# A change to a kernel

A Trainium2 kernel in raw Bass. Each change is traced through the code before it is run; then its result is given, and at the end why.

## The inputs

The reference program's inputs, by name, type and shape:

~~~text
L0_attn_x: float32 [32, 256, 128]
L0_attn_Wq: float32 [128, 128]
L0_attn_bq: float32 [128]
L0_attn_Wk: float32 [128, 128]
L0_attn_bk: float32 [128]
L0_attn_Wv: float32 [128, 128]
L0_attn_bv: float32 [128]
L0_attn_Wo: float32 [128, 128]
L0_attn_bo: float32 [128]
L0_attn_g: float32 [16]
L0_attn_Wg1: float32 [64, 128]
L0_attn_bg1: float32 [64]
L0_attn_Wg2: float32 [16, 64]
L0_attn_bg2: float32 [16]
L0_ffn_gate_w: float32 [128, 4]
L0_ffn_gate_b: float32 [4]
L0_ffn_dp_w1: float32 [128, 64]
L0_ffn_dp_b1: float32 [64]
L0_ffn_dp_w2: float32 [64, 1]
L0_ffn_dp_b2: float32 [1]
L0_ffn_ew1: float32 [4, 128, 256]
L0_ffn_eb1: float32 [4, 256]
L0_ffn_ew2: float32 [4, 256, 128]
L0_ffn_eb2: float32 [4, 128]
L0_c: float32 [32, 128]
L0_wmod: float32 [128, 768]
L1_attn_Wq: float32 [128, 128]
L1_attn_Wkv: float32 [128, 256]
L1_attn_Wo: float32 [128, 128]
L1_ffn_Wg: float32 [128, 8]
L1_ffn_bg: float32 [8]
L1_ffn_W1: float32 [8, 128, 512]
L1_ffn_b1: float32 [8, 512]
L1_ffn_W2: float32 [8, 512, 128]
L1_ffn_b2: float32 [8, 128]
L1_c: float32 [32, 128]
L1_wmod: float32 [128, 768]
~~~

## The kernel

This version passes the check below. Parts that the changes do not touch are left out, as marked.

~~~python
from contextlib import ExitStack
import concourse.bass as bass
from concourse import mybir
F32 = mybir.dt.float32
F16 = mybir.dt.float16
BF16 = mybir.dt.bfloat16
I32 = mybir.dt.int32
ALU = mybir.AluOpType
ACT = mybir.ActivationFunctionType
AX = mybir.AxisListType
B, T, D = 32, 256, 128
P = 128
TT = T // P
NT = B * TT
H, DH = 16, 8
HG = 4
NJ = H // HG
HID = 64
E0, F0 = 4, 2
E1, F1 = 8, 4
GT = 4
# ... lines 22 to 24 left out
SCALE = DH ** -0.5
NEG = -1e30
MSHIFT = 256.0
WSCALE = 16.0
CH = 8
# ... lines 30 to 36 stand in the diff
K_CUTS = [(math.log(math.exp(0.5 + 1.5 * (c - 1.0) / 3.0) - 1.0), op)
          for c, op in ((1.5, ALU.is_ge), (2.5, ALU.is_gt), (3.5, ALU.is_ge))]
SA, CA, GA, SB, CB, GB = range(6)
NX = [HID, E0 + HID, 0, E1]
NMOD = [(0, SA, CA), (0, SB, CB), (1, SA, CA), (1, SB, CB)]
def program(nc, a, out):
    ctx = ExitStack()
    with ctx:
        def sb(name, shape, dt=F32):
            return ctx.enter_context(nc.sbuf_tensor(name, shape, dt))
        def pb(name, shape, dt=F32):
            return ctx.enter_context(nc.psum_tensor(name, shape, dt))
# ... lines 49 to 57 stand in the diff
        wo = [sb(f"wo{l}", [P, D]) for l in range(2)]
        bqkv = sb("bqkv", [P, 3 * D])
        bo = sb("bo", [P, D])
# ... lines 61 to 64 left out
        wg2 = sb("wg2", [HID, H])
        bg2 = sb("bg2", [B, H])
        gst = sb("gst", [B, H])
        shared = sb("shared", [P, 2 * E1 * F1 * P])
        w16 = [sb("w16_0", [P, 2 * E0 * F0 * P])[:].bitcast(F16).rearrange("p (w r n) -> p w r n", w=2, r=2),
# ... lines 70 to 78 stand in the diff
        tri = sb("tri", [P, P], F16)
        ones16 = sb("ones16", [P, P], F16)
# ... lines 81 to 93 stand in the diff
        tops = [sb(f"top{k}", [P, QN, E1]) for k in range(2)]
        second = sb("second", [P, QN, 1])
        nblk = sb("nblk", [P, E1])
        nblki = sb("nblki", [P, E1], I32)
        blast = sb("blast", [P, E1])
        bexp = sb("bexp", [P, NBLK])
# ... lines 100 to 107 stand in the diff
        ident = sb("ident", [P, P])
        ident16 = sb("ident16", [P, P], F16)
# ... lines 110 to 116 left out
        free = pt[:].rearrange("p a b c -> p (a b c)")
# ... lines 118 to 128 left out
        hcur = sb("hcur", [P, 2, T])
# ... lines 130 to 132 left out
        rt1 = rt[:].rearrange("p n e -> p (n e)")[:, 0:QN * E1].rearrange("p (n e) -> p n e", e=E1)
        rank1 = rank[:].rearrange("p n e -> p (n e)")[:, 0:QN * E1].rearrange("p (n e) -> p n e", e=E1)
        rm = sb("rm", [P, NT, 1])
        kt = sb("kt", [P, NT, 1])
        ha = sb("ha", [P, T])
        qkv = sb("qkv", [P, 3, TT, D])
        qk = qkv[:, 0:2]
        sq = sb("sq", [P, 2, TT, D])
# ... lines 141 to 149 stand in the diff
        oT = sb("oT", [P, NJ, T])
        rs = sb("rs", [P, TT * H, 1])
        an = sb("an", [P, TT * H, DH])
        aT = sb("aT", [P, T])
        ao = sb("ao", [P, TT, D])
        mx = sb("mx", [P, TT, NJ, HG])
        GTOK = GT * P
        h16 = hT[:].bitcast(F16).rearrange("p (r n) -> p r n", r=2)
        hid = free.bitcast(F16).rearrange("p (e f r n) -> p e f r n", e=2, f=4, r=2)
# ... lines 159 to 165 stand in the diff
        cT3 = sb("cT3", [3 * E0, 2, GT * P], BF16)
        pick = [sb("pick0", [3 * E0, E0, P], BF16)]
# ... lines 168 to 175 stand in the diff
        M = pb("M", [P, 2, 512])
        bank = [SP[0][:, 0, :], SP[0][:, 1, :], SP[1][:, 0, :], SP[1][:, 1, :],
                OP[:, 0, :], OP[:, 1, :], M[:, 0, :], M[:, 1, :]]
# ... lines 179 to 187 stand in the diff
        row_out, row_in, gate_out, gate_in = sem("row_out"), sem("row_in"), sem("gate_out"), sem("gate_in")
        y_out = sem("y_out")
# ... lines 190 to 193 left out
        def sems(kind, n, names):
            return {k: sem(f"{kind}{n}_{k}") for k in names.split()}
        norm_s = [sems("norm", 0, "z zT h hT x xin gelu gmm gsum"),
                  sems("norm", 1, "z zT h hT x xin gelu rexp wload0 wload1 whi wlo"),
                  sems("norm", 2, "z zT h hT"),
                  sems("norm", 3, "z zT h x xin wload0 wload1 whi wlo")]
        att_s = [sems("att", l, "h proj qkv sT sE score exp pv o oT an aT aE wo wr x vs " + own)
# ... lines 201 to 207 stand in the diff
            eng.drain().then_inc(phase_end, 1)
            eng.wait_ge(phase_end, ENGINES * n)
        LOADS = [(wqkv[0], "wqkv0"), (wqkv[1], "wqkv1"), (wo[0], "wo0"), (wo[1], "wo1"),
# ... lines 211 to 213 left out
                 (b2[0], "b2_0"), (oT[0:2].rearrange("p j t -> p (j t)"), "b2r_1")]
# ... lines 215 to 217 left out
        CHUNKS = 4
# ... lines 219 to 223 left out
        def _(sp):
            for dst, name in CONDS:
                sp.dma_start(dst[:, :], a[name]).then_inc(c_in, 16)
            for dst, name in MODS:
                sp.dma_start(dst[:, :], a[name]).then_inc(mod_in, 16)
            xd = a["x"].rearrange("b (t p) d -> p (b t) d", p=P)
            for i in range(8):
                sp.dma_start(x_sb[:, i * 8:i * 8 + 8, :], xd[:, i * 8:i * 8 + 8, :]).then_inc(x_in[i], 16)
            sp.wait_ge(g_fin, 1)
            for n in range(4):
                sp.dma_start(g_dram[n], graw[:, n, :]).then_inc(row_out, 16)
            def spread(n):
                sp.wait_ge(row_out, 64)
# ... lines 237 to 239 left out
            sp.wait_ge(gl_fin, 1)
            sp.dma_start(gate_dram, gs[:]).then_inc(gate_out, 16)
            sp.wait_ge(gate_out, 16)
# ... lines 243 to 246 left out
            for n in range(1, 4):
                spread(n)
                if n != 2:
                    l = n // 2
                    for c in range(CHUNKS):
                        if c >= 2:
                            sp.wait_ge(norm_s[n]["wlo"], c - 1)
# ... lines 254 to 289 stand in the diff
            one_s = ones[:, 0:1].to_broadcast([P, T])
            pool.memset(ident[:], 0.0)
# ... lines 292 to 294 left out
            pool.affine_select(out=ident[:], in_=ident[:], compare_op=ALU.not_equal, fill=1.0,
                               base=0, pattern=[[-1, P]], channel_multiplier=1)
            pool.affine_select(out=maskQ[:], in_=maskQ[:], compare_op=ALU.is_ge, fill=NEG,
                               base=0, pattern=[[-1, P]], channel_multiplier=1)
            pool.drain()
            pool.tensor_copy(ident16[:], ident[:])
# ... lines 301 to 303 left out
            pool.memset(ones16[:], 1.0)
            pool.memset(minus[:], -1.0)
# ... lines 306 to 315 stand in the diff
                               base=-1, pattern=[[1, P]], channel_multiplier=-1)
            pool.drain().then_inc(rt_s["blank"], 1)
# ... lines 318 to 353 stand in the diff
                    pool.wait_ge(s["h"], b + 1)
                    if n % 2:
                        pool.tensor_tensor(h16[:, 1, bass.ts(b, T)], hcur[:, par, :], h16[:, 0, bass.ts(b, T)],
                                           ALU.subtract).then_inc(s["hT"], 1)
                    else:
                        pool.tensor_tensor(hT[:, bass.ts(b, T)], hcur[:, par, :], one_s[:, 0:T],
                                           ALU.mult).then_inc(s["hT"], 1)
# ... lines 361 to 363 left out
            def weight_low(n):
                s, l = norm_s[n], n // 2
                for c in range(CHUNKS):
                    pool.wait_ge(s["whi"], c + 1)
                    pool.tensor_tensor(weight_part(l, c, 1), stage(l, c), weight_part(l, c, 0),
                                       ALU.subtract).then_inc(s["wlo"], 1)
            def attention(l):
                s = att_s[l]
                def fetch(b, first=False):
                    if not first:
                        pool.wait_ge(s["proj"], 2 * b)
                    pool.tensor_tensor(ha[:], hT[:, bass.ts(b, T)], one_s[:, 0:T], ALU.mult).then_inc(s["h"], 1)
# ... lines 376 to 395 left out
                def select(b, u):
                    pool.wait_ge(s["exp"], CH * b + u + 1)
                    pool.tensor_tensor(spare[:, u:u + 1], ones[:], ones[:], ALU.mult)
                    for i in range(2):
                        diag = pt[:, u % 4, i, :].rearrange("p (k q) -> p k q", k=2)[:, :, 0:P]
                        last = pool.affine_select(out=diag, in_=diag, compare_op=ALU.is_ge, fill=0.0, base=0,
                                                  pattern=[[0, 2], [1, P]], channel_multiplier=-1)
# ... lines 403 to 433 left out
            def experts(l, E):
# ... lines 435 to 440 left out
                def one(g, par, nxt=True, first=False):
                    if nxt:
                        current(g + 1, 1 - par, first)
                    for e in range(1, E):
                        pool.wait_ge(s["term"], E * g + e + 1)
                        pool.tensor_tensor(acc[:, par, :], acc[:, par, :], term[:, e % 2, :],
                                           ALU.add).then_inc(s["acc"], 1)
# ... lines 448 to 467 left out
            pool.memset(st[:], 0.0)
            pool.memset(vs[:], 0.0)
            pool.drain()
            pool.memset(vs[:, :, :, :, DH:DH + 1], 1.0)
            pool.memset(st[:, 1, :, 3, 0:1], MSHIFT)
# ... lines 473 to 481 stand in the diff
        @block.scalar
        def _(act):
# ... lines 484 to 486 left out
            for dst, name in LOADS:
                act.dma_start(dst[:] if name != "b2r_1" else dst, a[name]).then_inc(w_in, 16)
            act.wait_ge(w_in, 16 * len(LOADS))
            def norm(n):
                s, (l, sh, sc) = norm_s[n], NMOD[n]
                def mod(b, par, first=False):
                    act.wait_ge(s["zT"], b + 1)
                    if not first:
                        act.wait_ge(s["hT"], b - 1)
# ... lines 496 to 521 left out
            act.activation(gs[:], gst[:], ACT.Exp, scale=-1.0)
            act.drain().then_inc(gl_exp, 1)
# ... lines 524 to 531 stand in the diff
                def prep(b, par, which=(0, 1)):
                    n = 3 if l else 2
                    for i, dst in enumerate([qsT[:, par], ksT[:, par]]):
# ... lines 535 to 537 left out
                        act.activation(dst.rearrange("p j t -> p (j t)"),
                                       M[:, i, :].bitcast(F16), ACT.Copy).then_inc(s["sE"], 1)
                def prep_again(b, par):
                    if l:
                        act.wait_ge(s["sT"], 3 * b + 3)
                        for half in range(2):
                            cols = slice(half * 512, half * 512 + 512)
                            act.activation(qsT[:, par].rearrange("p j t -> p (j t)")[:, cols],
                                           M[:, 0, :].bitcast(F16)[:, cols], ACT.Copy).then_inc(s["sE"], 1)
                def tail_o(b, i, first=False):
                    act.wait_ge(s["pv"], CH * b + 4 * i + 4)
                    if i == 0 and not first:
                        act.wait_ge(s["oT"], 2 * b)
                    act.activation(oT[:].rearrange("p j t -> p (j t)")[:, i * 512:i * 512 + 512],
                                   OP[:, i, :], ACT.Copy).then_inc(s["o"], 1)
                def tail_a(b):
                    act.wait_ge(s["aT"], b + 1)
                    act.activation(aT[:], OP[:, 1, 0:T], ACT.Copy).then_inc(s["aE"], 1)
# ... lines 556 to 590 left out
            def weight_high(n, c):
                s, l = norm_s[n], n // 2
                act.wait_ge(s[f"wload{c % 2}"], 16 * (c // 2 + 1))
                act.activation(weight_part(l, c, 0), stage(l, c), ACT.Copy, scale=WSCALE)
                act.drain()
                act.activation(stage(l, c), stage(l, c), ACT.Copy, scale=WSCALE).then_inc(s["whi"], 1)
# ... lines 597 to 603 left out
            def norm_rows():
                s, r, (l, sh, sc) = norm_s[3], rt_s, NMOD[3]
                for b in range(B + 3):
                    if b < B:
                        act.wait_ge(s["zT"], b + 1)
                        if b >= 2:
                            act.wait_ge(r["lo"], b - 1)
                            act.wait_ge(s["x"], b - 1)
                            act.wait_ge(r["bk"], b - 1)
                        for dst in (hh[:, b % 2, 0, :], hcur[:, b % 2, :]):
                            last = act.activation(dst, bank[b % 2][:, 0:T], ACT.Identity,
# ... lines 615 to 628 stand in the diff
            def blocks():
                k = blk_s
                for g in range(NBLK):
                    e = act.value_load(bexpi[0:1, g:g + 1], min_val=0, max_val=E1 - 1)
                    for f in range(F1):
                        act.wait_ge(k["hid"], F1 * g + f + 1)
                        if f == 0 and g >= 2:
                            act.wait_ge(k["y"], g - 1)
                        if g:
                            act.wait_ge(k["lo"], F1 * (g - 1) + f + 1)
                        bias = b1[1][:, bass.ds(e * F1 + f, 1)]
                        act.activation(hid1[:, g % 2, f, 0, :], bank[f], ACT.Relu, bias=bias, scale=1.0 / WSCALE)
                        act.activation(relu[:, f, :], bank[f], ACT.Relu, bias=bias,
                                       scale=1.0 / WSCALE).then_inc(k["relu"], 1)
            def experts(l, E, F):
                s = exp_s[l]
                def one(g, par, first=False):
                    for e in range(E):
                        for f in range(F):
                            k = e * F + f
                            act.wait_ge(s["hid"], E * F * g + k + 1)
                            if f == 0 and not (first and par == 0 and e < 2):
                                act.wait_ge(s["y"], E * g + e - 1)
                            if not (first and par == 0 and k < 4):
                                act.wait_ge(s["lo"], E * F * g + k - 3)
                            act.activation(hid[:, e % 2, f, 0, :], bank[k % 4], ACT.Relu,
                                           bias=b1[l][:, k:k + 1], scale=1.0 / WSCALE)
                            act.activation(relu[:, k % 4, :], bank[k % 4], ACT.Relu,
                                           bias=b1[l][:, k:k + 1], scale=1.0 / WSCALE).then_inc(s["relu"], 1)
# ... lines 658 to 660 left out
                        act.activation(crow[:, e % 2, :], bank[6], ACT.Copy).then_inc(s["rowE"], 1)
# ... lines 662 to 682 left out
        def _(dve):
            def first_stats(chunks):
                for i in chunks:
                    dve.wait_ge(x_in[i], 16)
                    for k in range(8):
# ... lines 688 to 697 stand in the diff
            b2w = oT[0:2].rearrange("p j t -> p (j t)")
            dve.tensor_scalar(b2w, b2w, WSCALE, None, ALU.mult)
# ... lines 700 to 702 left out
            dve.scalar_tensor_tensor(b2r[:], b2r[:], ident[0:2, 1:2], b2w, ALU.mult, ALU.subtract)
# ... lines 704 to 824 left out
            def attention(l):
# ... lines 826 to 860 left out
                def prep_split(b, first=False):
# ... lines 862 to 873 left out
                    for w in range(2):
                        src = heads[:, w * TT * H:(w + 1) * TT * H, :]
                        lo = st[:, 0, :, 1:4:2, :] if w == 0 else st[:, 1, :, 2:4, :]
# ... lines 877 to 882 left out
                def prep_max(b, k):
                    dve.wait_ge(s["mfill"], 12 * b + k + 1)
                    jj, g = k // 4, k % 4
                    to = mx[:, 1, 2 * jj:2 * jj + 2, g:g + 1] if k < 8 else mx[:, 0, :, g:g + 1]
# ... lines 887 to 904 left out
                def tail_x(b, first=False):
# ... lines 906 to 918 left out
                    xs = x_sb[:, bass.ts(b, TT), :]
# ... lines 920 to 975 left out
                tile_stats(NT - TT, TT)
            def norm_rows():
# ... lines 978 to 987 stand in the diff
                            dve.wait_ge(s["zT"], b - 1)
                        for t in range(TT):
# ... lines 990 to 995 stand in the diff
                                          bank[2 + b % 2][:, 0:TT * E1].rearrange("p (t x) -> p t x", t=TT),
                                          bx[3][:].unsqueeze(1).to_broadcast([P, TT, E1]), ALU.add).then_inc(s["xin"], 1)
                    if b >= QB + 1 and (b - 1) % QB == 0:
                        choose((b - 1) // QB - 1)
                    if b >= QB + 3 and (b - 3) % QB == 0:
                        place((b - 3) // QB - 1)
                table()
            def choose(q):
# ... lines 1004 to 1007 left out
                beats, at = [], 0
# ... lines 1009 to 1022 left out
                if q:
                    dve.wait_ge(r["pos"], q)
# ... lines 1025 to 1028 left out
                dve.drain().then_inc(r["sel"], 1)
# ... lines 1030 to 1035 left out
                dve.tensor_tensor(second[:], second[:], rm[:, 0:QN], ALU.subtract).then_inc(r["m2"], 1)
            def place(q):
                r = rt_s
                at = slice(QN * q, QN * (q + 1))
                base = base_e[:].unsqueeze(1).to_broadcast([P, QN, E1])
                dve.wait_ge(r["pos"], q + 1)
                dve.tensor_tensor(rank1, bank[4][:, 0:QN * E1].rearrange("p (n e) -> p n e", e=E1), base, ALU.add)
                dve.drain()
                for k in range(2):
                    dve.tensor_tensor(rt1, rank1, tops[k][:], ALU.mult)
                    dve.drain()
                    dve.tensor_reduce(rm[:, 0:QN], rt1, AX.X, ALU.add)
                    dve.drain()
# ... lines 1049 to 1065 stand in the diff
                dve.tensor_copy(seen16[:], seen[:])
                dve.drain().then_inc(r["count"], 1)
                dve.wait_ge(r["counts"], 1)
                dve.tensor_scalar(nblki[:], bank[4][:, 0:E1], float(BLK - 1), None, ALU.add)
                dve.drain()
                dve.tensor_scalar(nblki[:], nblki[:], BLK.bit_length() - 1, None, ALU.logical_shift_right)
# ... lines 1072 to 1093 left out
                dve.scalar_tensor_tensor(browi[:], bsum[:], float(BLK), bexp[:], ALU.mult, ALU.add)
                dve.drain().then_inc(r["table"], 1)
            def blocks():
                k = blk_s
                def take(g):
                    dve.wait_ge(k["xT"], g + 1)
                    if g >= 2:
# ... lines 1101 to 1127 stand in the diff
                    if g:
                        leave(g - 1)
                    low(g, 2)
                    if g + 1 < NBLK:
# ... lines 1132 to 1153 stand in the diff
                if l == 0:
                    for k, (cut, op) in enumerate(K_CUTS):
                        dst = kt if k == 0 else rm
                        dve.tensor_scalar(dst[:], zdp[:], dpb2[:, 0:1], cut, ALU.add, op)
                        dve.drain()
                        if k:
                            dve.tensor_tensor(kt[:], kt[:], rm[:], ALU.add)
# ... lines 1161 to 1164 left out
                beats, at = [], 0
# ... lines 1166 to 1210 left out
            def experts(l, E, F):
# ... lines 1212 to 1222 left out
                def weigh(g, par, e, first=False, head=False):
                    dve.wait_ge(s["y"], E * g + e + 1)
                    dve.wait_ge(s["rowE"], E * g + e + 1)
                    if e == 0:
                        if not first:
                            dve.wait_ge(s["turn"], g - 1)
                        to = acc[:, par, :]
                    else:
# ... lines 1231 to 1234 left out
                        to = term[:, e % 2, :]
                    dve.scalar_tensor_tensor(to, bank[4 + e % 2], b2[l][:, e:e + 1], crow[:, e % 2, :],
                                             ALU.add, ALU.mult).then_inc(s["term"], 1)
                def finish(g, first=False):
# ... lines 1239 to 1247 left out
                    xs = x_sb[:, bass.ts(g, GT), :]
                    dve.tensor_tensor(xs, xs, xo, ALU.add).then_inc(s["done"], 1)
# ... lines 1250 to 1292 left out
        def _(pe):
# ... lines 1294 to 1356 left out
            def attention(l):
# ... lines 1358 to 1365 left out
                def turn_stack(b, w, bankno):
                    to = M[:, bankno, :].bitcast(F16)
# ... lines 1368 to 1378 left out
                def prep_max(b, par, k):
# ... lines 1380 to 1384 left out
                    to, g = M[:, k % 2, :], k % 4
# ... lines 1386 to 1439 left out
                def tail_turn(b, t):
# ... lines 1441 to 1444 left out
                    to = OP[:, 1]
# ... lines 1446 to 1448 left out
                def tail_an(b):
                    pe.wait_ge(s["an"], 2 * b + 2)
                    to = OP[:, 1]
# ... lines 1452 to 1455 left out
                def tail_wo(b):
                    pe.wait_ge(s["aE"], b + 1)
                    to = OP[:, 1, T:T + TT * D]
# ... lines 1459 to 1482 left out
                def one1(b, par, first=False, tail=True, nxt=True, nxt2=True):
                    done = 0
# ... lines 1485 to 1547 left out
            def experts(l, E, F):
# ... lines 1549 to 1567 left out
                def row(g, par, e, first):
# ... lines 1569 to 1613 left out
            def norm_rows():
                s, r = norm_s[3], rt_s
                def back(b):
# ... lines 1617 to 1619 left out
                    to = bank[6 + b % 2].bitcast(F16)
# ... lines 1621 to 1646 left out
                pe.wait_ge(r["count"], 1)
                pe.wait_ge(r["slot"], NQ)
                pe.matmul(bank[4][:, 0:E1], ones16[:], seen16[:], start=True, stop=True).then_inc(r["counts"], 1)
            def positions(q):
                r = rt_s
                pe.wait_ge(r["sel"], q + 1)
                if q:
                    pe.wait_ge(r["slot"], q)
                to = bank[4][:, 0:QN * E1].rearrange("p (n e) -> p n e", e=E1)
                pe.matmul(to, tri[:], pick16[:], start=True, stop=False, skip_group_check=True)
                for n in range(QN - 1):
                    pe.matmul(to[:, n + 1:QN, :], ones16[:], pick16[:, n:n + 1, :].to_broadcast([P, QN - 1 - n, E1]),
                              start=False, stop=False, skip_group_check=True)
                pe.matmul(to, ones16[:], seen16[:].unsqueeze(1).to_broadcast([P, QN, E1]),
                          start=False, stop=True, skip_group_check=True).then_inc(r["pos"], 1)
            def blocks():
# ... lines 1663 to 1675 stand in the diff
                        pe.wait_ge(k["xE"], g + 1)
                    if g:
                        pe.wait_ge(k["relu"], F1 * (g - 1) + f + 1)
                    for n, (u, v) in enumerate(PARTS):
                        last = pe.matmul(bank[f], w16[1][:, 0, u, bass.ds(e * (F1 * P) + f * P, P)], hg[:, g % 2, v, :],
                                         start=(n == 0), stop=(n == 2))
                    last.then_inc(k["hid"], 1)
                def outputs(g, f, e):
                    to = bank[4 + g % 2].rearrange("p (g d) -> p g d", g=4)
                    if f == 0:
                        if g >= 2:
                            pe.wait_ge(k["yE"], g - 1)
                        pe.matmul(to, minus[:], b2r[:, bass.ds(e * D, D)].unsqueeze(1).to_broadcast([2, 4, D]),
                                  start=True, stop=False, skip_group_check=True)
                    pe.wait_ge(k["lo"], F1 * g + f + 1)
# ... lines 1691 to 1763 left out
def kernel(**inputs):
    import concourse.bacc as bacc
    from concourse.bass_utils import run_bass_kernel_spmd
# ... lines 1767 to 1773 stand in the diff
~~~

## The check

Each version is built for the chip and then run in the instruction-level simulator with its race detector on. The run must end, and the outputs must be finite and agree with the reference within bounds. A version can fail by a data race, a semaphore race, a deadlock, NaN or inf, wrong values, a read of memory that it has not written, or a refusal by the build. The simulator fills memory that was never written with NaN and refuses most reads of bytes that still belong to an earlier tile.

## Change 1, to the kernel above

~~~diff
--- before.py
+++ after.py
@@ -30,7 +30,7 @@
 BLK = 512
 ROWS_E = B * T
 NBLK = 2 * B * T // BLK + E1 - 1
-FLD = 264
+RW = 2 * D + 4
 NQ = 4
 QB, QN = B // NQ, NT // NQ
 import math
@@ -49,9 +49,9 @@
         def sem(name):
             return ctx.enter_context(nc.semaphore(name))
         x_sb = sb("x_sb", [P, NT, D])
-        hTr = sb("hT", [P, NT * FLD // 2])
+        hTr = sb("hT", [P, 2 * QN * RW])
         hT = hTr[:, 0:NT * P]
-        hrow = hTr[:].bitcast(F16).rearrange("p (n c) -> p n c", c=FLD)
+        hrow = hTr[:].rearrange("p (k n c) -> p k n c", k=2, c=RW)
         rows = sb("rows", [P, B, D])
         modT = [sb(f"modT{l}", [P, 6, B]) for l in range(2)]
         wqkv = [sb(f"wqkv{l}", [P, 3 * D]) for l in range(2)]
@@ -70,9 +70,8 @@
                shared[:].bitcast(F16).rearrange("p (w r n) -> p w r n", w=2, r=2)]
         b1 = [sb("b1_0", [P, E0 * F0]), sb("b1_1", [P, E1 * F1])]
         b2 = [sb("b2_0", [P, E0])]
-        logit1 = sb("logit1", [P, 2 * FLD])
-        logit = [sb("logit0", [P, NT, E0]), logit1[:, 0:NT * E1].rearrange("p (n e) -> p n e", e=E1)]
-        blank = logit1[:].bitcast(F16).rearrange("p (n c) -> p n c", c=FLD)
+        logit = [sb("logit0", [P, NT, E0]), sb("logit1", [P, NT, E1])]
+        blank = shared[:, 2 * NJ * T:2 * NJ * T + 4 * RW].rearrange("p (n c) -> p n c", c=RW)
         comb3 = [sb("comb3_0", [P, NT, 3, E0], BF16)]
         b2r = sb("b2r", [2, E1 * D], F16)
         minus = sb("minus", [2, P], F16)
@@ -81,13 +80,11 @@
         base_e = sb("base_e", [P, E1])
         rank0 = sb("rank0", [P, E1])
         toki = sb("toki", [P, NT], I32)
-        lane = sb("lane", [P, 1], I32)
         offi = sb("offi", [P, 4], I32)
-        offs = sb("offs", [P, 4])
         bidx = sb("bidx", [P, NBLK], I32)
         bidf = sb("bidf", [P, NBLK])
         slot = sb("slot", [P, NT, 2], I32)
-        c12 = sb("c12", [P, NT, 2])
+        cpair = sb("cpair", [P, QN, 2])
         seen = sb("seen", [P, E1])
         seen16 = sb("seen16", [P, E1], F16)
         pick16 = sb("pick16", [P, QN, E1], F16)
@@ -100,8 +97,8 @@
         bsum = sb("bsum", [P, NBLK])
         bexpi = sb("bexpi", [P, NBLK], I32)
         browi = sb("browi", [P, NBLK], I32)
-        dest = sb("dest", [P, 2, 4], I32)
-        destf = sb("destf", [P, 2, 3, 4])
+        dest = sb("dest", [P, 4, 4], I32)
+        gain = sb("gain", [P, 4, 4])
         zdp = sb("zdp", [P, NT, 1])
         gsum = sb("gsum", [HID, B])
         gateB = sb("gateB", [P, B, H])
@@ -141,9 +138,8 @@
         n2 = sb("n2", [P, 2 * TT * H, 1])
         rn = sb("rn", [P, 2 * TT * H, 1])
         nt = sb("nt", [P, 2 * TT * H, 1])
-        str_ = sb("st", [P, 4 * FLD])
-        st = str_[:, 0:TT * H * 4 * DH].bitcast(F16).rearrange("p (w n g d) -> p w n g d", w=2, g=4, d=DH)
-        xg = str_[:].bitcast(F16).rearrange("p (k n c) -> p k n c", k=2, c=FLD)
+        str_ = sb("st", [P, TT * H * 4 * DH])
+        st = str_[:].bitcast(F16).rearrange("p (w n g d) -> p w n g d", w=2, g=4, d=DH)
         qsT = shared[:, 0:NJ * T].bitcast(F16).rearrange("p (b j t) -> p b j t", b=2, j=NJ)
         ksT = sb("ksT", [P, 2, NJ, T], F16)
         vs = sb("vs", [P, 2, TT, H, 32])
@@ -159,7 +155,7 @@
         relu = vs[:].rearrange("p a t h c -> p (a t h c)").rearrange("p (k n) -> p k n", k=4)
         crow = oT[:].rearrange("p j t -> p (j t)").rearrange("p (k n) -> p k n", k=2)
         term = ksT[:].rearrange("p a j t -> p (a j t)").bitcast(F32).rearrange("p (k n) -> p k n", k=2)
-        acc = str_[:, 0:TT * H * 4 * DH].rearrange("p (k n) -> p k n", k=2)
+        acc = str_[:].rearrange("p (k n) -> p k n", k=2)
         xo = sq[:].rearrange("p w t d -> p (w t) d")
         cmp = ksT[:].rearrange("p a j t -> p (a j t)")
         ccur = [sb("ccur0", [P, 2, GT, 3 * E0], BF16)]
@@ -168,8 +164,8 @@
         hh = vs[:].rearrange("p a t h c -> p (a t h c)")[:, 0:2 * T].bitcast(F16).rearrange("p (k v n) -> p k v n", k=2, v=2)
         hid1 = free.bitcast(F16).rearrange("p (k f v n) -> p k f v n", k=2, f=F1, v=2)
         hg = ksT[:].rearrange("p a j t -> p (a j t)").rearrange("p (k v n) -> p k v n", k=2, v=2)
-        ys = oT[:].rearrange("p j t -> p (j t)").rearrange("p (k r d) -> p k r d", k=2, d=D)
-        yb = free.rearrange("p (k a t d) -> p k a t d", k=8, a=2, t=TT)
+        xg = hTr[:, 0:16 * RW].rearrange("p (k n c) -> p k n c", k=4, c=RW)
+        ys = hTr[:, 16 * RW:16 * RW + 16 * D].rearrange("p (k n d) -> p k n d", k=4, d=D)
         ge = z[:].rearrange("p a t d -> p (a t d)")[:, 0:NBLK * E1].rearrange("p (n e) -> p n e", e=E1)
         SP = [pb("SP0", [P, 2, 512]), pb("SP1", [P, 2, 512])]
         OP = pb("OP", [P, 2, 512])
@@ -179,9 +175,7 @@
         g_dram = [nc.dram_tensor(f"g_dram{n}", (B, D), F32, kind="Internal").ap() for n in range(4)]
         gate_dram = nc.dram_tensor("gate_dram", (B, H), F32, kind="Internal").ap()
         HROWS = E1 * (ROWS_E + BLK)
-        DUMP = 2 * B * T
-        h_dram = nc.dram_tensor("h_dram", (HROWS, FLD), F16, kind="Internal").ap()
-        y_dram = nc.dram_tensor("y_dram", (DUMP + NBLK * BLK, D), F32, kind="Internal").ap()
+        h_dram = nc.dram_tensor("h_dram", (HROWS, RW), F32, kind="Internal").ap()
         phase_end = sem("phase_end")
         w_in, c_in, mod_in = sem("w_in"), sem("c_in"), sem("mod_in")
         x_in = [sem(f"x_in{i}") for i in range(8)]
@@ -201,7 +195,7 @@
                  for l, own in enumerate(["stack guess rn", "mfill mred mrow kE sel"])]
         exp_s = [sems("exp", 0, "c cT cE hid relu lo row rowE y term acc turn done")]
         rt_s = sems("route", 0, "lo bk bkE sel pos m2 ex slot count counts table blank blanked rows")
-        blk_s = sems("blk", 0, "xT xE hid relu lo y yE dst in0 in1 out0 out1 comb done yin0 yin1 yin2 yin3 yin4 yin5 yin6 yin7")
+        blk_s = sems("blk", 0, "xT xE hid relu lo y yE dst in0 in1 in2 in3 out")
         block = ctx.enter_context(nc.Block())
         ENGINES = 5
         def phase(eng, n):
@@ -254,36 +248,25 @@
                         sp.dma_start(stage(l, c), a[f"w{c // 2 + 1}_{l}"][:, (c % 2) * COLS[l] // 2:
                                                                          (c % 2 + 1) * COLS[l] // 2]
                                      ).then_inc(norm_s[n][f"wload{c % 2}"], 16)
+                    if n == 3:
+                        od = out[0:B * T, :].rearrange("(n p) d -> p n d", p=P)
+                        for i in range(4):
+                            sp.dma_start(od[:, QN * i:QN * (i + 1), :], x_sb[:, QN * i:QN * (i + 1), :]).then_inc(y_out, 16)
                 phase(sp, 2 * n + 1)
                 if n < 3:
                     phase(sp, 2 * n + 2)
-            od = out.rearrange("b (t p) d -> p (b t) d", p=P)
             k = blk_s
             sp.wait_ge(rt_s["table"], 1)
             sp.wait_ge(rt_s["rows"], 16 * 2 * NT)
             for g in range(NBLK):
                 row = sp.value_load(browi[0:1, g:g + 1], min_val=0, max_val=HROWS - BLK)
-                if g >= 2:
-                    sp.wait_ge(k["xT"], g - 1)
-                    sp.wait_ge(k["dst"], g - 1)
-                sp.dma_start(xg[:, g % 2].rearrange("p r w -> p (r w)"),
-                             h_dram[bass.ds(row, BLK), :].rearrange("(p g) c -> p (g c)", g=4)).then_inc(k[f"in{g % 2}"], 16)
-            sp.wait_ge(k["out0"], 16 * 4 * ((NBLK + 1) // 2))
-            sp.wait_ge(k["out1"], 16 * 4 * (NBLK // 2))
-            yd = y_dram[0:DUMP, :].rearrange("(a n p) d -> p a n d", a=2, p=P)
-            sp.wait_ge(k["y"], NBLK)
-            for b in range(B):
-                if b >= 8:
-                    sp.wait_ge(k["comb"], b - 7)
-                for a_ in range(2):
-                    sp.dma_start(yb[:, b % 8, a_], yd[:, a_, TT * b:TT * b + TT, :]).then_inc(k[f"yin{b % 8}"], 16)
-                if b >= 6:
-                    sp.wait_ge(k["done"], b - 5)
-                    sp.dma_start(od[:, TT * (b - 6):TT * (b - 5), :], x_sb[:, TT * (b - 6):TT * (b - 5), :]).then_inc(y_out, 16)
-            for b in range(B - 6, B):
-                sp.wait_ge(k["done"], b + 1)
-                sp.dma_start(od[:, TT * b:TT * b + TT, :], x_sb[:, TT * b:TT * b + TT, :]).then_inc(y_out, 16)
-            sp.wait_ge(y_out, 16 * B)
+                if g >= 4:
+                    sp.wait_ge(k["yE"], g - 3)
+                sp.dma_start(xg[:, g % 4].rearrange("p n c -> p (n c)"),
+                             h_dram[bass.ds(row, BLK), :].rearrange("(p g) c -> p (g c)", g=4)).then_inc(k[f"in{g % 4}"], 16)
+            sp.wait_ge(y_out, 16 * 4)
+            sp.wait_ge(rt_s["blanked"], 32)
+            sp.wait_ge(k["out"], 16 * 4 * NBLK)
             phase(sp, 8)
         @block.gpsimd
         def _(pool):
@@ -306,10 +289,9 @@
             for e in range(E1):
                 pool.memset(base_e[:, e:e + 1], float(e * ROWS_E))
                 pool.memset(rank0[:, e:e + 1], float(E1 - 1 - e))
-            pool.memset(blank[:], 0.0)
-            pool.iota(toki[:], pattern=[[P, NT]], base=0, channel_multiplier=0)
+            pool.memset(blank, 0.0)
+            pool.iota(toki[:], pattern=[[P, NT]], base=0, channel_multiplier=1)
             pool.iota(offi[:], pattern=[[1, 4]], base=0, channel_multiplier=4)
-            pool.iota(lane[:], pattern=[[1, 1]], base=0, channel_multiplier=1)
             pool.iota(bidx[:], pattern=[[1, NBLK]], base=0, channel_multiplier=0)
             pool.drain()
             pool.affine_select(out=tri[:], in_=tri[:], compare_op=ALU.is_ge, fill=0.0,
@@ -318,36 +300,28 @@
             pool.memset(vs[:], 0.0)
             pool.drain()
             pool.memset(vs[:, :, :, :, DH:DH + 1], 1.0)
-            def keep_low():
-                s, r = norm_s[3], rt_s
-                for b in range(B):
-                    pool.wait_ge(s["h"], b + 1)
-                    if b >= 2:
-                        pool.wait_ge(r["bk"], b - 1)
-                    pool.tensor_tensor(hh[:, b % 2, 1, :], hcur[:, b % 2, :], hh[:, b % 2, 0, :],
-                                       ALU.subtract).then_inc(r["lo"], 1)
-                    if b % QB == QB - 1 and b > QB:
-                        send(b // QB - 1)
             def send(q):
                 r = rt_s
                 if q == 0:
-                    pool.wait_ge(r["blanked"], 16)
+                    pool.wait_ge(r["blanked"], 32)
                 pool.wait_ge(r["slot"], q + 1)
                 pool.wait_ge(r["bkE"], QB * (q + 1))
-                for n in range(QN * q, QN * (q + 1)):
+                for n in range(QN):
                     for k in range(2):
                         pool.indirect_dma_start(
-                            out=h_dram, out_offset=bass.IndirectOffsetOnAxis(ap=slot[:, n, k:k + 1], axis=0),
-                            in_=hrow[:, n, :], in_offset=None).then_inc(r["rows"], 16)
+                            out=h_dram, out_offset=bass.IndirectOffsetOnAxis(ap=slot[:, QN * q + n, k:k + 1], axis=0),
+                            in_=hrow[:, q % 2, n, :], in_offset=None).then_inc(r["rows"], 16)
             def spread_y():
                 k = blk_s
+                pool.wait_ge(y_out, 16 * 4)
                 for g in range(NBLK):
                     pool.wait_ge(k["yE"], g + 1)
-                    pool.wait_ge(k["dst"], g + 1)
+                    if g:
+                        pool.wait_ge(k["out"], 16 * 4 * g)
                     for r in range(4):
                         pool.indirect_dma_start(
-                            out=y_dram, out_offset=bass.IndirectOffsetOnAxis(ap=dest[:, g % 2, r:r + 1], axis=0),
-                            in_=ys[:, g % 2, r, :], in_offset=None).then_inc(k[f"out{g % 2}"], 16)
+                            out=out, out_offset=bass.IndirectOffsetOnAxis(ap=dest[:, g % 4, r:r + 1], axis=0),
+                            in_=ys[:, g % 4, r, :], in_offset=None, compute_op=ALU.add).then_inc(k["out"], 16)
             def keep(n):
                 s = norm_s[n]
                 def one(b, par):
@@ -473,9 +447,9 @@
             phase(pool, 5)
             attention(1)
             phase(pool, 6)
-            keep_low()
             weight_low(3)
-            send(NQ - 1)
+            for q in range(NQ):
+                send(q)
             phase(pool, 7)
             spread_y()
             phase(pool, 8)
@@ -524,8 +498,9 @@
             phase(act, 1)
             act.wait_ge(rt_s["blank"], 2)
             act.dma_start(h_dram.rearrange("(k p g) c -> p k (g c)", p=P, g=4),
-                          blank[:].rearrange("p r w -> p (r w)").unsqueeze(1).to_broadcast([P, HROWS // BLK, 4 * FLD])
+                          blank.rearrange("p n c -> p (n c)").unsqueeze(1).to_broadcast([P, HROWS // BLK, 4 * RW])
                           ).then_inc(rt_s["blanked"], 16)
+            act.dma_start(out[B * T:, :].rearrange("(p g) d -> p g d", g=4), blank[:, :, 0:D]).then_inc(rt_s["blanked"], 16)
             def attention(l):
                 s = att_s[l]
                 W = 512 if l == 0 else 384
@@ -615,14 +590,22 @@
                                                   bias=modT[l][:, sh, b:b + 1], scale=modT[l][:, sc, b:b + 1])
                         last.then_inc(s["h"], 1)
                     if b >= 3:
-                        act.wait_ge(r["bk"], b - 2)
-                        act.activation(hrow[:, TT * (b - 3):TT * (b - 2), 0:2 * D],
-                                       bank[6 + (b - 3) % 2].bitcast(F16)[:, 0:4 * P].rearrange("p (t w) -> p t w", t=TT),
+                        at, q = b - 3, (b - 3) // QB
+                        act.wait_ge(r["bk"], at + 1)
+                        if q >= 2 and at % QB == 0:
+                            act.wait_ge(r["rows"], 16 * 2 * QN * (q - 1))
+                        place = hrow[:, q % 2, TT * (at % QB):TT * (at % QB) + TT, :]
+                        act.activation(place[:, :, 0:D].bitcast(F16),
+                                       bank[6 + at % 2].bitcast(F16)[:, 0:4 * P].rearrange("p (t c) -> p t c", t=TT),
+                                       ACT.Copy)
+                        act.activation(place[:, :, D:2 * D], rows[:, at:at + 1, :].to_broadcast([P, TT, D]),
                                        ACT.Copy).then_inc(r["bkE"], 1)
                     if b >= QB + 2 and (b - 2) % QB == 0:
                         route_exp((b - 2) // QB - 1)
-                for c in range(CHUNKS):
-                    weight_high(3, c)
+                    if b == 2:
+                        act.wait_ge(r["blanked"], 32)
+                    if 2 <= b < 2 + CHUNKS:
+                        weight_high(3, b - 2)
             def route_exp(q):
                 act.wait_ge(rt_s["m2"], q + 1)
                 act.activation(second[:], second[:], ACT.Exp).then_inc(rt_s["ex"], 1)
@@ -688,10 +671,7 @@
                         dve.bn_stats(stats[:, 8 * i + k, :], x_sb[:, 8 * i + k, :])
             dve.wait_ge(rt_s["blank"], 1)
             dve.tensor_copy(bidf[:], bidx[:])
-            dve.memset(blank[:, :, 2 * D:2 * D + 1], float(B * T))
-            dve.memset(blank[:, :, 2 * D + 2:2 * D + 3], -1.0)
-            dve.memset(blank[:, :, 2 * D + 3:2 * D + 4], 1.0)
-            dve.tensor_copy(offs[:], offi[:])
+            dve.tensor_scalar(blank[:, :, 2 * D:2 * D + 1], offi[:].unsqueeze(2), float(B * T), None, ALU.add)
             dve.memset(seen[:], 0.0)
             dve.drain().then_inc(rt_s["blank"], 1)
             dve.wait_ge(w_in, 16 * len(LOADS))
@@ -978,10 +958,6 @@
                 s, r, n = norm_s[3], rt_s, 3
                 dve.drain()
                 statistics()
-                dve.wait_ge(r["blanked"], 16)
-                dve.memset(hrow[:, :, 2 * D + 3:FLD], 0.0)
-                dve.tensor_copy(hrow[:, :, 2 * D], toki[:])
-                dve.tensor_copy(hrow[:, :, 2 * D + 1], lane[:].to_broadcast([P, NT]))
                 for b in range(B + 4):
                     if b < B:
                         if b >= 2:
@@ -990,6 +966,12 @@
                             k = TT * b + t
                             dve.tensor_scalar(z[:, b % 2, t, :], x_sb[:, k, :], mean[:, k:k + 1], rstd[:, k:k + 1],
                                               ALU.subtract, ALU.mult).then_inc(s["z"], 1)
+                    if 1 <= b <= B:
+                        par = (b - 1) % 2
+                        dve.wait_ge(s["h"], b)
+                        if b >= 3:
+                            dve.wait_ge(r["bk"], b - 2)
+                        dve.tensor_tensor(hh[:, par, 1, :], hcur[:, par, :], hh[:, par, 0, :], ALU.subtract).then_inc(r["lo"], 1)
                     if 2 <= b < B + 2:
                         dve.wait_ge(s["x"], b - 1)
                         dve.tensor_tensor(logit[1][:, TT * (b - 2):TT * (b - 1), :],
@@ -1049,17 +1031,22 @@
                     dve.tensor_copy(slot[:, at, k:k + 1], rm[:, 0:QN])
                 dve.tensor_tensor(rt1, tops[0][:], base, ALU.mult)
                 dve.drain()
-                dve.tensor_reduce(rm[:, 0:QN], rt1, AX.X, ALU.add)
-                dve.drain()
-                dve.tensor_copy(hrow[:, at, 2 * D + 2:2 * D + 3], rm[:, 0:QN])
+                if q >= 2:
+                    dve.wait_ge(r["rows"], 16 * 2 * QN * (q - 1))
+                fields = hrow[:, q % 2, :, 2 * D:2 * D + 4]
+                dve.tensor_reduce(fields[:, :, 3:4], rt1, AX.X, ALU.add)
+                dve.tensor_copy(fields[:, :, 0:1], toki[:, at].unsqueeze(2))
+                dve.wait_ge(r["ex"], q + 1)
+                dve.tensor_scalar(rm[:, 0:QN], second[:], 1.0, None, ALU.add)
+                dve.drain()
+                dve.reciprocal(rm[:, 0:QN], rm[:, 0:QN])
+                dve.drain()
+                dve.tensor_scalar(cpair[:, :, 0:1], rm[:, 0:QN], 1.0 / WSCALE, None, ALU.mult)
+                dve.scalar_tensor_tensor(cpair[:, :, 1:2], rm[:, 0:QN], 1.0 / WSCALE, second[:], ALU.mult, ALU.mult)
+                dve.drain()
+                dve.tensor_copy(fields[:, :, 1:2], cpair[:, :, 1:2])
+                dve.tensor_tensor(fields[:, :, 2:3], cpair[:, :, 0:1], cpair[:, :, 1:2], ALU.subtract)
                 dve.drain().then_inc(r["slot"], 1)
-                dve.wait_ge(r["ex"], q + 1)
-                c1, c2 = c12[:, at, 0:1], c12[:, at, 1:2]
-                dve.tensor_scalar(rm[:, 0:QN], second[:], 1.0, None, ALU.add)
-                dve.drain()
-                dve.reciprocal(c1, rm[:, 0:QN])
-                dve.drain()
-                dve.tensor_tensor(c2, c1, second[:], ALU.mult)
             def table():
                 r = rt_s
                 dve.drain()
@@ -1101,27 +1088,26 @@
                         dve.wait_ge(k["hid"], F1 * (g - 1))
                     dve.tensor_copy(hg[:, g % 2].rearrange("p v n -> p (v n)"), bank[6 + g % 2].bitcast(F16)).then_inc(k["xE"], 1)
                 def targets(g):
-                    if g >= 2:
-                        dve.wait_ge(k[f"out{g % 2}"], 64 * (g // 2))
-                    tile_, lane_, first, empty = [xg[:, g % 2, :, 2 * D + c] for c in range(4)]
-                    dve.tensor_scalar(destf[:, g % 2, 0], first, bexp[:, g:g + 1], float(B * T), ALU.not_equal, ALU.mult)
-                    dve.tensor_tensor(destf[:, g % 2, 1], tile_, lane_, ALU.add)
-                    dve.scalar_tensor_tensor(destf[:, g % 2, 2], offs[:], float(g * BLK), empty, ALU.add, ALU.mult)
-                    dve.drain()
-                    dve.tensor_tensor(destf[:, g % 2, 0], destf[:, g % 2, 0], destf[:, g % 2, 1], ALU.add)
-                    dve.drain()
-                    dve.tensor_tensor(dest[:, g % 2], destf[:, g % 2, 0], destf[:, g % 2, 2], ALU.add).then_inc(k["dst"], 1)
+                    token, c2, dc, first = [xg[:, g % 4, :, 2 * D + c] for c in range(4)]
+                    dve.wait_ge(k[f"in{g % 4}"], 16 * (g // 4 + 1))
+                    if g >= 4:
+                        dve.wait_ge(k["out"], 16 * 4 * (g - 3))
+                    dve.tensor_copy(dest[:, g % 4], token)
+                    dve.scalar_tensor_tensor(gain[:, g % 4], first, bexp[:, g:g + 1], dc, ALU.is_equal, ALU.mult)
+                    dve.drain()
+                    dve.tensor_tensor(gain[:, g % 4], gain[:, g % 4], c2, ALU.add)
                 def low(g, f):
                     dve.wait_ge(k["relu"], F1 * g + f + 1)
                     dve.tensor_tensor(hid1[:, g % 2, f, 1, :], relu[:, f, :], hid1[:, g % 2, f, 0, :],
                                       ALU.subtract).then_inc(k["lo"], 1)
                 def leave(g):
                     dve.wait_ge(k["y"], g + 1)
-                    dve.tensor_scalar(ys[:, g % 2].rearrange("p r d -> p (r d)"), bank[4 + g % 2], 1.0 / WSCALE, None,
-                                      ALU.mult).then_inc(k["yE"], 1)
+                    for r in range(4):
+                        last = dve.scalar_tensor_tensor(ys[:, g % 4, r, :], bank[4 + g % 2][:, r * D:(r + 1) * D],
+                                                        gain[:, g % 4, r:r + 1], xg[:, g % 4, r, D:2 * D], ALU.mult, ALU.mult)
+                    last.then_inc(k["yE"], 1)
                 take(0)
                 for g in range(NBLK):
-                    dve.wait_ge(k[f"in{g % 2}"], 16 * (g // 2 + 1))
                     targets(g)
                     low(g, 0)
                     low(g, 1)
@@ -1132,22 +1118,6 @@
                         take(g + 1)
                     low(g, 3)
                 leave(NBLK - 1)
-                for b in range(B):
-                    dve.wait_ge(k[f"yin{b % 8}"], 32 * (b // 8 + 1))
-                    for t in range(TT):
-                        n = TT * b + t
-                        dve.tensor_scalar(yb[:, b % 8, 0, t], yb[:, b % 8, 0, t], c12[:, n, 0:1], None, ALU.mult)
-                    dve.drain()
-                    for t in range(TT):
-                        n = TT * b + t
-                        dve.scalar_tensor_tensor(xo[:, TT * (b % 2) + t, :], yb[:, b % 8, 1, t], c12[:, n, 1:2], yb[:, b % 8, 0, t],
-                                                 ALU.mult, ALU.add)
-                    dve.drain().then_inc(k["comb"], 1)
-                    sum2 = xo[:, TT * (b % 2):TT * (b % 2) + TT, :]
-                    dve.tensor_tensor(sum2, sum2, rows[:, b:b + 1, :].to_broadcast([P, TT, D]), ALU.mult)
-                    dve.drain()
-                    xs = x_sb[:, TT * b:TT * b + TT, :]
-                    dve.tensor_tensor(xs, xs, sum2, ALU.add).then_inc(k["done"], 1)
             def route(n, l, E):
                 s = norm_s[n]
                 dve.drain()
@@ -1663,13 +1633,13 @@
                 k = blk_s
                 PARTS = [(0, 0), (0, 1), (1, 0)]
                 def take(g):
-                    pe.wait_ge(k[f"in{g % 2}"], 16 * (g // 2 + 1))
+                    pe.wait_ge(k[f"in{g % 4}"], 16 * (g // 4 + 1))
                     if g >= 2:
                         pe.wait_ge(k["xE"], g - 1)
                     to = bank[6 + g % 2].bitcast(F16).rearrange("p (v g n) -> p v g n", v=2, g=4)
                     for r in range(4):
                         for v in range(2):
-                            last = pe.transpose(to[:, v, r, :], xg[:, g % 2, r, v * P:(v + 1) * P], ident16[:])
+                            last = pe.transpose(to[:, v, r, :], xg[:, g % 4, r, v * D // 2:(v + 1) * D // 2].bitcast(F16), ident16[:])
                     last.then_inc(k["xT"], 1)
                 def hidden(g, f, e):
                     if f == 0:
@@ -1767,7 +1737,7 @@
     nc = bacc.Bacc("TRN2", target_bir_lowering=False, num_devices=1)
     arrays = layout(inputs)
     aps = {n: nc.dram_tensor(f"in_{n}", v.shape, F32, kind="ExternalInput").ap() for n, v in arrays.items()}
-    out = nc.dram_tensor("out", (B, T, D), F32, kind="ExternalOutput").ap()
+    out = nc.dram_tensor("out", (B * T + BLK, D), F32, kind="ExternalOutput").ap()
     program(nc, aps, out)
     r = run_bass_kernel_spmd(nc, [{f"in_{n}": v for n, v in arrays.items()}], core_ids=[0])
-    return r.results[0]["out"]
+    return r.results[0]["out"][0:B * T].reshape(B, T, D)
~~~

### Trace

1. The diff, in order.
   - Constants: `RW` = 260 replaces `FLD`; `hTr` holds 2·16·260 = 8320 floats per partition; `hrow` becomes fp32 with two halves `k`.
   - `blank` moves into `shared[2048:3088]`; `logit1` stands alone; `cpair`, `gain` and a four-slot `dest` are new; `lane`, `offs`, `c12`, `destf` go.
   - `st` shrinks; `xg` and `ys` move into `hTr`; `y_dram` goes; `out` gains 512 rows.
   - Semaphores: `in0..in3` and one `out` replace `out0/out1`, `comb`, `done`, `yin*`.
   - SP stores `x_sb` in phase 7 and feeds four `xg` slots.
   - Pool: `keep_low` goes, `send` reads a half of `hrow`, `spread_y` accumulates into `out`.
   - ACT: second blank store, gate rows written into `hrow`, new `rows` waits, `weight_high` inside the loop.
   - DVE: low parts moved here, `place` writes all fields, `targets` and `leave` rewritten, combine loop removed. PE: slot index changes.

2. Sizes. QN = 16, QB = 8. `xg` is 16·260 = 4160 floats and `ys` ends at 4160 + 2048 = 6208 < 8320. `hT` needs 8192. `blank` ends at 3088 < 8192. `h_dram` has 8·8704 = 69632 rows = 136·512, so the blank store divides evenly.

3. Blank contents: Pool clears it and makes `offi`, then increments `blank`; DVE waits for 1 and writes 8192 + 4p + g in field 0. Other fields stay 0, so `gain` is 0 and the gate is 0. Those tokens lie in 8192..8703, inside the enlarged `out`, and differ within a block. ACT waits `blanked` 32 at b = 2 before `weight_high` overwrites `shared`. Other users of `shared` between phases 1 and 6 are partly in left-out lines; nothing printed takes 2048..3088.

4. Does ACT read `rows` before they arrive? `spread(3)` runs in phase 7, and ACT first reads `rows` at b = 3. At b = 2 it calls `weight_high(3, 0)`, which waits for `wload0`, a DMA that SP issues after `spread(3)`. Whether `spread` itself waits for `row_in` is in left-out lines 237 to 239. The printed chain orders the read if it does; no fault can be shown here.

5. Low parts on DVE: at b = 1 it waits `h` 1 and writes `hh[:, 0, 1]`; at b = 3 it waits `bk` 1 before reusing par 0. At b = 32 par is 1 and `bk` 30 is awaited. ACT has the matching `lo` and `bk` waits before overwriting `hcur` and `hh`.

6. Field values: `fields` 0..3 are token, c2/16, (c1−c2)/16, first expert's base. `targets` forms `(first == bexp)*dc + c2`, giving c1/16 for the first expert and c2/16 for the second. `leave` multiplies the PSUM bank by this and by the gate: one PSUM and one SBUF tensor input, legal by the Trainium skill's PSUM page. PE bitcasts `v*64:(v+1)*64` floats to 128 halves, matching the fp16 pair layout ACT wrote.

7. Block slots: for g = 4 SP waits `yE` 1, so block 0 has been transposed, targeted and left before `xg[0]` is refilled. `targets(4)` waits `out` 64. Pool waits `out` 64·g before issuing block g, so at most one block's accumulates are in flight and 64 can only mean block 0 complete. The same holds at the last block. Tokens within one block are distinct. The gain add has no drain before the last `leave`, but `leave` waits `y`, which follows PE's wait on `lo`, incremented by a later DVE instruction. That closes it.

8. Output: SP stores `x_sb` with four increments to `y_out`; Pool waits all 64 before accumulating. The phase 8 end waits `out` for all blocks. `xg` fills wait `rows` at 16·2·64 = 2048, the full total.

9. Reuse of a `hrow` half. ACT: `if q >= 2 and at % QB == 0:` then `act.wait_ge(r["rows"], 16 * 2 * QN * (q - 1))`. For q = 2 this is at = 16, b = 19, value 512. DVE's `place(2)` has the same wait at b = 27. The 512 is meant to be the 32 DMAs of `send(0)`. Question: can other increments make it up?

10. `send(1)` waits only `slot` 2 and `bkE` 16; it has no wait on `rows`. `bkE` 16 comes from ACT at b = 18. `slot` 2 comes from `place(1)` at DVE b = 19, which needs `ex` 2, given by ACT at b = 18 in `route_exp(1)`. Neither depends on ACT passing its wait at b = 19. So Pool may issue 32 more DMAs on the same semaphore while those of q = 0 are in flight and ACT is waiting for 512. By b = 27 the DVE wait for 512 sits amid q = 1's increments likewise; q = 3's wait for 1024 meets those of `send(2)`.

11. Does issue on one Pool queue order them? The Trainium skill's DMA page says each DMA's 16 increments come from engines that finish independently, nothing orders DMAs across engines, and two DMAs in flight sharing a semaphore can let a partial threshold pass before the earlier one has landed. With 31 DMAs of q = 0 complete and 15 increments of the last, one early increment from q = 1 gives 512. ACT then overwrites `hrow` half 0 while a q = 0 row may still be read.

12. Does any other wait separate the two sends? `weight_low(3)` precedes all sends. `slot` and `bkE` are produced without reference to `rows` for q = 1. The earlier version awaited `rows` only at its total, where no later increment existed. No printed line closes this.

13. Deadlock check: ACT at b = 19 needs `send(0)`, which needs `slot` 1 (DVE b = 11), `bkE` 8 (ACT b = 10) and `blanked` 32. All precede. ACT at b = 27 needs `send(1)`, ready by b = 19. No cycle.

14. Weighing: arithmetic, slots and the block pipeline close. What remains is the partial count on `rows`, a wait that increments of two quarters can meet, with an overwrite of the scatter source behind it as a consequent data race. The ambiguity lies in the dependency structure itself, and the semaphore fault precedes the write it guards. The forecast is a semaphore race on `rows` in phase 7.

Verdict before the run: it fails with a semaphore race (chance of passing: 14 in 100).

### Result

The version failed with a semaphore race.

~~~text
SemaphoreRace: Activation (I-4030) waits for semaphore $230 route0_rows >= 512, which can be met by Pool (I-1690) (incremented it to 16), Pool (I-1693) (incremented it to 32), Pool (I-1696) (incremented it to 48), Pool (I-1699) (incremented it to 64), Pool (I-1702) (incremented it to 80), Pool (I-1705) (incremented it to 96), Pool (I-1708) (incremented it to 112), Pool (I-1711) (incremented it to 128), Pool (I-1714) (incremented it to 144), Pool (I-1717) (incremented it to 160), Pool (I-1720) (incremented it to 176), Pool (I-1723) (incremented it to 192), Pool (I-1726) (incremented it to 208), Pool (I-1729) (incremented it to 224), Pool (I-1732) (incremented it to 240), Pool (I-1735) (incremented it to 256), Pool (I-1738) (incremented it to 272), Pool (I-1741) (incremented it to 288), Pool (I-1744) (incremented it to 304), Pool (I-1747) (incremented it to 320), Pool (I-1750) (incremented
~~~

## Trying a fix

Steps 9 to 12 found it. The 512 that Activation (I-4030) awaits on route0_rows is q = 2's wait; the listed Pool increments, cut at I-1750, climb from 16. `send(q)` must await the earlier quarters' full count, which also covers `place` and the later 1024.

~~~diff
--- before.py
+++ after.py
@@ -307,4 +307,6 @@
                 pool.wait_ge(r["slot"], q + 1)
                 pool.wait_ge(r["bkE"], QB * (q + 1))
+                if q:
+                    pool.wait_ge(r["rows"], 16 * 2 * QN * q)
                 for n in range(QN):
                     for k in range(2):
~~~

Pool now issues quarter q only after 512·q, so each uncounted increment follows all counted ones for both ACT and DVE waits at 512 and 1024. SP still awaits 2048. The new waits depend only on scatters already issued, so they add no cycle. No space is used. The remaining risk is a second fault hidden by the first, above all in left-out `spread` or in the accumulating stores; the printed counts there close. Chance of passing: 82 in 100.

The patched version passed the check.

The pass confirms that awaiting the earlier quarters' full count clears the race; the patched version was not run on a chip. It cures the fault, but gives up overlap between the quarters' scatters. The wait of 1536 before `send(3)` is more order than needed: its `slot` 4 and `bkE` 32 already follow the waits for 1024. A semaphore for each half of `hrow`, chosen by `q % 2`, would be another place to mend: ACT and DVE would then await 512 on their half's semaphore, and SP 1024 on each.

## Why change 1 failed

The rule, from the DMA page of the Trainium skill: a DMA's increments come from engines that finish independently, so DMAs in flight on one semaphore can fill each other's count. Before the change only the total was awaited, with no increment left to come.

A chip could be harmed: the same page records stale reads from such sharing on trn2. Here ACT could overwrite `hrow` half 0 during a read (not run).

The trace in hindsight. The forecast of a semaphore race was right. Steps 9 and 10 decided it, and step 11 supplied the rule. Steps 3 and 4 leaned on left-out lines for `shared` and the arrival of `rows`, and step 7 on the unprinted increment of `y`. Those parts are unchanged in the patched version, so its pass settles them for that check, not for the chip.

To carry over. For a wait on part of a DMA semaphore's count, check that each DMA outside that count is issued either after the wait has passed or after the counted increments are all in. If neither holds, its increments can stand in for the counted ones.
